# A change to a kernel

A Trainium2 kernel in raw Bass. Each change is traced through the code before it is run; then its result is given, and at the end why.

## The inputs

The reference program's inputs, by name, type and shape:

~~~text
L0_attn_x: float32 [8, 512, 128]
L0_attn_wq1: float32 [64, 64]
L0_attn_bq1: float32 [64]
L0_attn_wk1: float32 [64, 64]
L0_attn_bk1: float32 [64]
L0_attn_wv1: float32 [64, 64]
L0_attn_bv1: float32 [64]
L0_attn_wo1: float32 [64, 64]
L0_attn_bo1: float32 [64]
L0_attn_wq2: float32 [64, 64]
L0_attn_bq2: float32 [64]
L0_attn_wk2: float32 [64, 64]
L0_attn_bk2: float32 [64]
L0_attn_wv2: float32 [64, 64]
L0_attn_bv2: float32 [64]
L0_attn_wo2: float32 [64, 64]
L0_attn_bo2: float32 [64]
L0_attn_g1: float32 [64]
L0_attn_be1: float32 [64]
L0_attn_g2: float32 [64]
L0_attn_be2: float32 [64]
L0_attn_w_ff1: float32 [512, 128]
L0_attn_b_ff1: float32 [512]
L0_attn_w_ff2: float32 [128, 512]
L0_attn_b_ff2: float32 [128]
L0_attn_g_ff: float32 [128]
L0_attn_be_ff: float32 [128]
L0_ffn_Wg: float32 [128, 16]
L0_ffn_w1: float32 [16, 128, 512]
L0_ffn_w2: float32 [16, 512, 128]
L1_attn_Wq: float32 [128, 128]
L1_attn_Wk: float32 [128, 128]
L1_attn_Wv: float32 [128, 128]
L1_attn_Wo: float32 [128, 128]
L1_ffn_gate_w: float32 [8, 128]
L1_ffn_gate_b: float32 [8]
L1_ffn_w0: float32 [8, 256, 128]
L1_ffn_b0: float32 [8, 256]
L1_ffn_w1: float32 [8, 256, 128]
L1_ffn_b1: float32 [8, 256]
L1_ffn_w2: float32 [8, 128, 256]
L1_ffn_b2: float32 [8, 128]
~~~

## The kernel

This version passes the check below. Parts that the changes do not touch are left out, as marked.

~~~python
import math
from contextlib import ExitStack
import numpy as np
import concourse.bass as bass
from concourse import mybir
F32, BF16 = mybir.dt.float32, mybir.dt.bfloat16
U32, I32 = mybir.dt.uint32, mybir.dt.int32
ALU = mybir.AluOpType
ACT = mybir.ActivationFunctionType
AX = mybir.AxisListType
P = 128
NB, S, D = 8, 512, 128
QT = S // P
NT = NB * QT
# ... lines 15 to 17 left out
STRIP = 64
PARTS = 6
ROW_ALIBI = PARTS * HD
ROW_SHIFT = ROW_ALIBI + 3
ROW_END = ROW_SHIFT + 2
VW = 32
SCALE = 1.0 / math.sqrt(HD)
EPS = 1e-5
MASK = -1.0e30
BIG = 3.0e38
E0, F0 = 16, 512
CAP = NB * S // E0
FC0 = F0 // P
E1, F1, TOP = 8, 256, 2
FC1 = F1 // P
SLOTS1 = 2 * P
CT1 = SLOTS1 // P
TILES1 = NB * S * TOP // SLOTS1 + E1
FILLS = NB * S // SLOTS1
PACK1 = 2 * F1 + FC1 * D + 2 * FC1 + D
C_IDENT = 0
C_HOLT = C_IDENT + P
N_HOLT = QT * (QT + 1) // 2
C_BEFORE = C_HOLT + N_HOLT * P
C_MASK_QK = C_BEFORE + P
C_MASK_KQ = C_MASK_QK + P
C_EXP0 = C_MASK_KQ + P
C_EXP1 = C_EXP0 + E0
C_FILL = C_EXP1 + E1
C_DUMP = C_FILL + FILLS
C_TILE = C_DUMP + NT
C_END = C_TILE + TILES1
def holt_block(st, tt):
    return st * QT - st * (st - 1) // 2 + tt - st
def constants():
    c = np.zeros((P, C_END), np.float32)
    n = np.arange(P)
    c[:, C_IDENT:C_IDENT + P] = np.eye(P)
    c[:, C_BEFORE:C_BEFORE + P] = n[:, None] < n[None, :]
    row, col = n[:, None] % STRIP, n[None, :STRIP]
    c[:, C_MASK_QK:C_MASK_QK + P] = np.where(n[None, :] > n[:, None], MASK, 0)
    c[:, C_MASK_KQ:C_MASK_KQ + STRIP] = MASK
    c[:, C_MASK_KQ + STRIP:C_MASK_KQ + P] = np.where(col < row, MASK, 0)
    c[:, C_EXP0:C_EXP0 + E0] = np.arange(E0) - E0
    c[:, C_EXP1:C_EXP1 + E1] = np.arange(E1) - E1
    c[:, C_FILL:C_FILL + FILLS] = SLOTS1 * np.arange(FILLS)
    c[:, C_DUMP:C_DUMP + NT] = E0 * CAP + P * np.arange(NT)[None, :] + n[:, None]
    c[:, C_TILE:C_TILE + TILES1] = np.arange(TILES1)
    alpha, beta = 0.1, 0.1
    level, trend = np.zeros(S), np.zeros(S)
    level[0] = 1.0
    rows = [level]
    for t in range(1, S):
        x = np.zeros(S)
        x[t] = 1.0
        new = alpha * x + (1 - alpha) * (level + trend)
        trend = beta * (new - level) + (1 - beta) * trend
        level = new
        rows.append(level)
    holt = np.stack(rows, 1)
    for st in range(QT):
        for tt in range(st, QT):
            at = C_HOLT + holt_block(st, tt) * P
            c[:, at:at + P] = holt[st * P:(st + 1) * P, tt * P:(tt + 1) * P]
    return c
def alibi():
    base = 2.0 ** (-8.0 / H)
    slopes = np.array([np.float32(base ** i) for i in range(1, H + 1)], np.float32)
    order = [2 * g + j for j in range(2) for g in range(NG)]
    return (slopes[order][:, None] * (np.arange(S) - S // 2)[None, :].astype(np.float32)).astype(np.float32)
class Tally:
    def __init__(self, adds):
        self.adds, self.n = adds, {}
    def at(self, name):
        return self.n.get(name, 0)
    def step(self, step):
        for name, k in self.adds(step).items():
            self.n[name] = self.n.get(name, 0) + k
def wait(eng, sem, value):
    if value > 0:
# ... lines 98 to 104 stand in the diff
PLACES = 32
FROM_CHIP = 3
BANKS, RING, MAX_BANK, SUM_BANK, MISC_BANK = 8, 3, 3, 6, 7
MISC = {
    0: {0: [("zTa", 2)], 1: [("ln3a", -2), ("zT", 2)], 2: [("shift", 0, 1)], 3: [("ln3b", -2), ("norm", -1, QT - 1)], 4: [("q", 2)],
        5: [("onT", -1)], 6: [("k", 2)], 7: [("proj", -1)], 8: [("pmom", -1, 0), ("v", 1), ("load", 3)], 9: [("pmom", -1, 1), ("x2T", -2)],
        10: [("ln1", -1), ("z", 1)], 11: [("logits", -2)], 12: [("gather", -1), ("norm", 0, 0)], 16: [("yT", -1), ("fetch", 2, 0)],
        17: [("ff1", -1, 0)], 18: [("ff1", -1, 1)], 19: [("norm", 0, 1)], 20: [("ff1", -1, 2)], 21: [("ff1", -1, 3)],
        22: [("shift", 1, 0)], 23: [("gate", -1), ("ff2a", -1)], 24: [("ff2", -1)], 25: [("tanh", -1), ("fmom", -1, 0)], 26: [("fmom", -1, 1)],
        27: [("ln2", -1), ("norm", 0, 2), ("gz", -1)], 29: [("mix", -1)], 31: [("store", -1)]},
    1: {0: [("zT", 2)], 2: [("shift", 0, 1)], 4: [("norm", -1, QT - 1)], 6: [("q", 2)], 8: [("k", 2)], 9: [("onT", -1)],
        11: [("v", 1)], 13: [("norm", 0, 0)], 15: [("proj", -1)], 18: [("fetch", 2, 0)], 19: [("shift", 1, 0)], 21: [("norm", 0, 1)],
        29: [("norm", 0, 2)]},
}
LAST0 = {
    **MISC[0], 12: [("gather", -1)], 16: [("fetch", 2, 0)], 17: [("yT", -1)], 18: [("ff1", -1, 0)], 19: [("ff1", -1, 1)], 20: [("ff1", -1, 2)], 21: [("ff1", -1, 3)],
    27: [("ln2", -1), ("gz", -1)], 30: [("mix", -1)],
}
NEXT1 = {
    **MISC[0], 1: [], 2: [("ln3a", -2)], 3: [("ln3b", -2)], 9: [], 11: [], 6: [("x2T", -2)], 7: [("logits", -2)],
}
def mixed(d, load, *at):
    places = {}
    for place, name in zip((load, *at), ("loadx", "gather", "gate", "tanh", "gz", "mix", "store")):
        if place is not None:
            places.setdefault(place, []).append((name, d))
    return places
def merged(*tables):
    places = {}
    for table in tables:
        for place, steps in table.items():
            places.setdefault(place, []).extend(steps)
    return places
def sends(lo, *places):
    table = {}
    for t, place in enumerate(places, lo):
        table.setdefault(place, []).append(("send", 0, t))
    return table
def routed(g, choose, count, ends, slots, weigh, table):
    return merged(*({place: [("choose", 0, (g, part))]} for part, place in enumerate(choose)), {count: [("count", 0, g), ("place", 0, (g, 0))]},
                  {ends: [("place", 0, (g, 1))]}, {slots: [("place", 0, (g, 2))]}, {weigh: [("weigh", 0, g)]}, {table: [("place", 0, (g, 3))]})
EXTRA = {
    -2: {5: [("rstd0", 0, 2)], 7: [("rstd0", 0, 3)], **{8 + i: [("gates", 0, i)] for i in range(NB + 1)}},
    -1: {0: [("choose0", 0, 0)], 2: [("choose0", 0, 1)], 4: [("count0", 0)], 5: [("scan0", 0), ("wide", 0)], 9: [("fold", 0)], 14: [("slots0", 0)], 17: [("weigh0", 0)],
         18: [("send0", 0, 0)], 24: [("send0", 0, 1)]},
    0: {8: [("send0", 0, 2)], 16: [("send0", 0, 3)], 26: [("positions", 0)]},
    2: {24: [("masks", 0)]},
    NB - 3: routed(0, (13, 15, 18, 21), 25, 29, 30, 28, 31),
# ... lines 153 to 161 stand in the diff
    if layer == 0:
        (quad, kt), c = divmod(i // 4, QT), i % 4
        return c % 2, (), [(2 * quad + c // 2, kt, 0, S, 0)]
    quad, e = divmod(i, 10)
    slot, j = 2 * quad + e % 4 // 2, e % 2
    if e < 4:
        return j, (0,), [(slot, 0, 0, S, 0)]
    if e < 8:
        return j, (0, 3), [(slot, 1, P, S, 0), (slot, 3, 3 * P, S, 3 * P)]
    return j, (0, 2), [(2 * quad + k, 2, 2 * P, S, 2 * P * k) for k in range(2)]
def max_unit(i, layer):
    half, r = divmod(i, UNITS[layer] // 2)
    if layer == 0:
        slot, r = divmod(r, 2 * QT)
        return half, 1 - r % 2, [(QT * half + slot, r // 2, 0, S, 0)]
    quad, e = divmod(r, 10)
    j, first = 1 - e % 2, QT * half + 2 * quad
    slot = first + e % 4 // 2
    if e < 4:
        return half, j, [(slot, 3, 0, S, 0)]
    if e < 8:
        return half, j, [(slot, 2, 0, 3 * P, 0), (slot, 0, 0, P, 3 * P)]
    return half, j, [(first + k, 1, 0, 2 * P, 2 * P * k) for k in range(2)]
def sums_of(layer):
    if layer == 0:
        return {4 * g + 3: g for g in range(H)}
    return {10 * u + last: 3 * u + k for u in range(QUADS) for k, last in enumerate((3, 7, 9))}
def ends_quad(group, layer):
    return (group + 1) % (QT if layer == 0 else 3) == 0
def plan(b):
    def live(d):
        return 0 <= b + d < STREAM
    def layer(d):
        return min(b + d, STREAM - 1) // NB
    steps = []
    def add(name, d, arg=0):
        steps.append((name, d, arg, layer(d)))
    def misc(place):
        for k in range(2):
            for step in ({NB: LAST0, ROUTE1: NEXT1}.get(b, MISC[0]) if k == 0 else MISC[1]).get(place, []):
                if not live(step[1]) or layer(step[1]) != k or step[0] == "load" and b + step[1] < FROM_CHIP:
                    continue
                if step[0] == "fetch":
                    fetch(*step[1:])
                else:
                    add(*step)
        for step in EXTRA.get(b, {}).get(place, []):
            add(*step)
    def fetch(d, half):
        add("fetch", d, (half, NB <= b + d < NB + 2))
    def total(d, group, late):
        add("sum", d, (group, late))
        if not late and ends_quad(group, layer(d)):
            add("take", d, group // (QT if layer(d) == 0 else 3))
    scores = UNITS[layer(0)] if live(0) else 0
    maxima = UNITS[layer(1)] if live(1) else 0
    units = max(scores, maxima)
    late = {}
    if live(-1):
        last = UNITS[layer(-1)]
        late = {at + RING - last: (-1, g) for at, g in sums_of(layer(-1)).items() if at + RING >= last}
    if live(0):
        late.update({at + RING: (0, g) for at, g in sums_of(layer(0)).items()})
    if live(1):
        fetch(1, 1)
    if b == -1:
        add("rest", 0)
    if live(-1) and layer(-1) == 0:
        add("loadx", -1)
    if b == STREAM:
        for at in sorted(late):
            add("sum", late[at][0], (late[at][1], RING - 1 - at))
        for name in ("tail_take", "tail_norm", "tail_turn", "tail_out"):
            for half in range(2):
                add(name, -1, half)
        return steps
    place = 0
    for u in range(units):
        si = u if u < scores else None
        mi = u * maxima // units if maxima and (u + 1) * maxima // units > u * maxima // units else None
        if maxima == units:
            mi = u
        steps.append(("unit", 0, (si, mi, layer(1)), layer(0)))
        if scores and u - 1 in late and ends_quad(late[u - 1][1], layer(late[u - 1][0])):
            d, g = late[u - 1]
            add("take", d, g // (QT if layer(d) == 0 else 3))
        if mi is not None and (mi + 1) % (maxima // 2) == 0:
# ... lines 249 to 255 stand in the diff
        misc(place)
        place += 1
    return steps
WORK = 18 * S
def adds(step):
    name, d, arg, layer = step
    both = {"misc": 1, "misc_free": 1}
    if name == "unit":
        return {**({"scores": 1, "probs": 1} if arg[0] is not None else {}), **({"max_in": 1, "max_out": 1} if arg[1] is not None else {})}
    if name == "fetch":
        return {f"strips{arg[0]}": 16 * (4 + 4 * arg[1])}
    table = {
        "load": {"z_in": 16}, "loadx": {"x_in": 16}, "sum": {"summed": 1}, "take": {"taken": 1},
        "norm": {**both, "dve": 1}, "zTa": {}, "zT": both,
        "q": {**both, "split": 1, "pool": 3, "q_out": 16 * PARTS}, "k": {**both, "split": 1, "pool": 3, "k_out": 16 * PARTS},
        "v": both, "z": both, "shift": {**both, "shift_in": 64}, "minus": {"dve": 1, "minus": 1},
        "onT": both, "yT": both, "ff1": both, "x2T": both, "logits": both,
        "proj": both, "pmom": {"dve": 1, **({"moments": 1, "rstd": 1, "pool": 1} if arg == 1 else {})},
        "fmom": {"dve": 1, **({"moments": 1, "rstd": 1, "pool": 1} if arg == 1 else {})},
        "ln1": {"pool": 3, "y": 1, "yb": 1}, "ff2a": {},
        "ff2": both,
        "ln2": {"pool": 2, "s": 1}, "gather": {"rows": 16 * QT * (1 if layer == 0 else TOP)},
        "gate": {"gate_in": 1, "pool": 0 if layer == 0 else 1}, "tanh": {"gate_tanh": 1}, "gz": {"gate_out": 1},
        "mix": {"pool": 1, "x2": 1}, "store": {"x2_out": 16}, "tail_take": {"tail_taken": 1},
        "tail_norm": {"tail_norm_in": 1, "tail_norm": 1, "dve": 1}, "tail_turn": {"tail_turn_in": 1, "tail_turn": 1},
        "tail_out": {"tail_out_in": 1, "tail_free": 1, "x2": 1, "x2_out": 16},
        "ln3a": {"dve": 1, "moments": 1, "rstd": 1, "pool": 1}, "ln3b": {"xn2": 1},
        "gates": {}, "rstd0": {}, "choose0": {}, "count0": {}, "scan0": {}, "slots0": {}, "weigh0": {}, "send0": {}, "wide": {}, "fold": both,
        "positions": {}, "masks": {}, "rest": {}, "choose": {}, "count": both, "place": {}, "weigh": {}, "send": {},
    }
    return table[name]
def batches():
    for b in range(-2, STREAM + 1):
        yield b, plan(b)
def columns(buf):
    at = [0]
    def take(n):
        at[0] += n
        return buf[:, at[0] - n:at[0]]
    return take
def attention(nc, const, psum, banks, strips, tokens, xn2, work, dram, weights, routes, out, setup_of, experts_of):
    with ExitStack() as ctx:
        def sb(name, shape, dt=F32):
            return ctx.enter_context(nc.sbuf_tensor(f"a_{name}", shape, dt))
        sems = {k: ctx.enter_context(nc.semaphore(f"a_{k}")) for k in (
            "z_in", "x_in", "scores", "probs", "summed", "taken", "misc", "misc_free", "split",
            "q_out", "k_out", "strips0", "strips1", "max_in", "max_out", "minus", "shift_in", "moments", "rstd",
            "y", "yb", "s", "rows", "gate_in", "gate_tanh", "gate_out",
            "x2", "x2_out", "xn2", "dve", "pool", "tail_taken", "tail_norm_in", "tail_norm", "tail_turn_in", "tail_turn", "tail_out_in", "tail_free")}
        ps_sum, ps_misc = banks[:, SUM_BANK, :], banks[:, MISC_BANK, :]
        q_strip, k_strip, v_aug = strips["q"], strips["k"], strips["v"]
        probs = [sb(f"probs{i}", [P, 4, S]) for i in range(2)]
        probs_c = sb("probs_c", [P, 4, S // 2])
        z_in, z_T = sb("z_in", [P, QT, D]), [sb(f"z_T{i}", [P, S]) for i in range(2)]
        whole = {k: sb(f"{k}_whole", [P, S]) for k in "qk"}
        parts = {k: sb(f"{k}_parts", [P, 3, S], BF16) for k in "qk"}
        rest = sb("rest", [P, S])
        neg_max = sb("neg_max", [P, 2, QT, NG])
        masked = sb("masked", [P, 2, S], BF16)
        minus = sb("minus", [P, QT, 2 * NG], BF16)
        shift = sb("shift", [2 * NG, S], BF16)
        o_strip = [sb(f"o_strip{i}", [P, S]) for i in range(2)]
        o_norm = [sb(f"o_norm{i}", [P, QT, D]) for i in range(2)]
        o_den = sb("o_den", [P, QT, 4])
        o_T = sb("o_T", [P, S])
        resid = [sb(f"resid{i}", [P, QT, D]) for i in range(3)]
        z, e_out, gz, sg, *others = (tokens[:, QT * i:QT * (i + 1), :] for i in range(NB))
        gathered = (others[:1], others[:TOP])
        y0, y1, y2 = others[1:]
        z_both = others[TOP:]
        take = columns(work)
        x_in, x2, s0_out, y3, y, yb, t0, t1, t2 = (take(S).rearrange("p (t d) -> p t d", t=QT) for _ in range(9))
        y_T, xn2_T, hid = take(S), take(S), take(FC0 * S).rearrange("p (c n) -> p c n", c=FC0)
        s1_out = resid
        norms = {k: (sb(f"{k}_stats", [P, n, 6]), sb(f"{k}_moments", [P, n, 2]), sb(f"{k}_veps", [P, n]), sb(f"{k}_rstd", [P, n]))
                 for k, n in (("pmom", 2 * QT), ("fmom", QT), ("ln3a", QT))}
        w_of = weights["by_layer"]
        w_ff1, w_ff2, b_ff1, bo, g12, be12, b_ff2, g_ff, be_ff, wg, bg = (weights[k] for k in (
            "w_ff1", "w_ff2", "b_ff1", "bo", "g12", "be12", "b_ff2", "g_ff", "be_ff", "gate_w1", "gate_b1"))
        bqk = {"q": weights["bqs"], "k": weights["bk"]}
        ident, ident_bf = const["ident"], const["ident_bf"]
        def by_batch(ap):
            return ap.rearrange("(b t p) d -> b p t d", b=NB, p=P)
        z_src = by_batch(dram["xn"])
        x_src = (by_batch(dram["x"]), by_batch(dram["x2"]))
        x_dst = (by_batch(dram["x2"]), by_batch(out))
# ... lines 342 to 344 left out
        routed = ((experts0_sems["placed"], 1, experts0_sems["weighed"], 3),
                  (experts1_sems["slots"], len(GROUPS1), experts1_sems["weighed"], 3 * len(GROUPS1)))
        with nc.Block() as block:
            @block.sync
            def _(sp):
                n = Tally(adds)
                setup["load_sync"](sp)
                for b, steps in batches():
# ... lines 353 to 356 left out
                    if b == MIX1:
                        experts1["tiles_sync"](sp)
                    for step in steps:
                        name, d, arg, layer = step
                        at = b + d - NB * layer
# ... lines 362 to 369 left out
                        if name == "loadx":
                            wait(sp, sems["x2"], n.at("x2"))
# ... lines 372 to 381 left out
                        if name == "fetch":
# ... lines 383 to 386 left out
                            wait(sp, sems["scores"], n.at("scores"))
# ... lines 388 to 409 left out
                        if name == "tail_out":
                            wait(sp, sems["x2"], n.at("x2") + 1)
                            sp.dma_start(x_dst[layer][at][:, 2 * arg:2 * arg + 2, :], x2[:, 2 * arg:2 * arg + 2, :]).then_inc(sems["x2_out"], 16)
                        if name == "store":
                            wait(sp, sems["x2"], n.at("x2"))
                            sp.dma_start(x_dst[layer][at], x2[:]).then_inc(sems["x2_out"], 16)
# ... lines 416 to 418 left out
            def _(pe):
# ... lines 420 to 437 left out
                for b, steps in batches():
# ... lines 439 to 442 left out
                    if b == NB - 1:
                        setup["masks_ready"](pe)
                    if b == 1 or b == MIX1:
# ... lines 446 to 449 left out
                    for step in steps:
# ... lines 451 to 453 left out
                        if name == "unit":
                            si, mi, max_layer = arg
                            q_now, k_now, q_next, k_next = q_strip[par], k_strip[par], q_strip[1 - par], k_strip[1 - par]
                            sbank, mbank = banks[:, n.at("scores") % RING, :], banks[:, MAX_BANK + n.at("max_in") % RING, :]
                            js, masked_s, score_pieces = score_unit(si, layer) if si is not None else (0, (), [])
                            half, jm, max_pieces = max_unit(mi, max_layer) if mi is not None else (0, 1, [])
                            def score_piece(i):
# ... lines 461 to 463 left out
                                if i == len(score_pieces) - 1 and not masked_s:
                                    mm.then_inc(sems["scores"], 1)
# ... lines 466 to 471 left out
                            if si is not None:
                                if si % (UNITS[layer] // 2) == 0:
                                    wait(pe, sems["shift_in"], n.at("shift_in"))
                                wait(pe, sems["probs"], n.at("probs") - (RING - 1))
                            if mi is not None:
                                if mi % (UNITS[max_layer] // 2) == 0:
# ... lines 478 to 486 left out
                            for i in range(2):
                                if masked_s:
                                    mm = mask_piece(sbank, masked_s, js, 1 - i, i == 1)
                                    mm.then_inc(sems["scores"], 1) if i == 1 else None
# ... lines 491 to 534 left out
                        if name == "zT" and layer == 1:
                            wait(pe, sems["xn2"], b + d - NB + 1)
                            claim()
                            for t in range(QT):
                                mm = pe.transpose(ps_misc[:, t * P:(t + 1) * P], xn2[:, QT * (b + d - NB) + t, :], ident[:])
# ... lines 540 to 612 left out
                            claim()
                            for t in range(QT):
                                mm = pe.transpose(ps_misc[:, t * P:(t + 1) * P], xn2[:, QT * (b + d) + t, :], ident[:])
                            mm.then_inc(sems["misc"], 1)
                        if name == "logits":
                            claim()
                            for t in range(QT):
                                mm = pe.matmul(ps_misc[:, t * E1:(t + 1) * E1], xn2_T[:, t * P:(t + 1) * P], wg[:], start=True, stop=True)
                            mm.then_inc(sems["misc"], 1)
                        n.step(step)
            @block.scalar
            def _(act):
                n = Tally(adds)
                setup["load_scalar"](act)
                for b, steps in batches():
                    if b == 0:
                        wait(act, experts0_sems["placed"], 1)
                        wait(act, experts0_sems["weighed"], 3)
                        setup["weights_ready"](act)
                    if b == 1:
                        experts0["tiles_scalar"](act)
                    if b == MIX1:
                        experts1["tiles_scalar"](act)
                    for step in steps:
                        name, d, arg, layer = step
                        at = b + d - NB * layer
                        causal, par = layer == 1, (b + d) % 2
                        if name == "unit" and arg[0] is not None:
                            si = arg[0]
                            bank = banks[:, n.at("scores") % RING, :]
                            e = si % 10
                            if si % 4 == 0 if layer == 0 else e in (0, 4, 8):
                                wait(act, sems["summed"], n.at("summed"))
                            wait(act, sems["scores"], n.at("scores") + 1)
                            if layer == 0:
                                act.activation(probs[si // 4 % 2][:, si % 4, :], bank, ACT.Exp).then_inc(sems["probs"], 1)
                            elif e < 8:
                                act.activation(probs[e // 4][:, e % 4, :], bank, ACT.Exp).then_inc(sems["probs"], 1)
                            else:
                                act.activation(probs_c[:, e - 8:4:2, :], bank.rearrange("p (k n) -> p k n", k=2), ACT.Exp).then_inc(sems["probs"], 1)
                        if name == "take":
                            wait(act, sems["summed"], n.at("summed"))
                            act.activation(o_strip[arg % 2][:], ps_sum, ACT.Copy).then_inc(sems["taken"], 1)
                        if name == "tail_take":
                            wait(act, sems["summed"], n.at("summed"))
                            part = slice(2 * P * arg, 2 * P * (arg + 1))
                            act.activation(o_strip[(QT - 1) % 2][:, part], ps_sum[:, part], ACT.Copy).then_inc(sems["tail_taken"], 1)
                        if name == "tail_turn":
                            wait(act, sems["tail_turn_in"], n.at("tail_turn_in") + 1)
                            part = slice(2 * P * arg, 2 * P * (arg + 1))
                            act.activation(o_T[:, part], banks[:, 2 + arg, part], ACT.Copy).then_inc(sems["tail_turn"], 1)
                        if name in ("zT", "onT", "yT", "x2T"):
                            wait(act, sems["misc"], n.at("misc") + 1)
                            dst = {"zT": z_T[par], "onT": o_T, "yT": y_T, "x2T": xn2_T}[name]
                            act.activation(dst[:], ps_misc, ACT.Copy).then_inc(sems["misc_free"], 1)
                        if name == "shift":
                            wait(act, sems["misc"], n.at("misc") + 1)
                            wait(act, sems["shift_in"], n.at("shift_in"))
                            act.activation(shift[:], ps_misc[0:2 * NG, :], ACT.Copy).then_inc(sems["misc_free"], 1)
                        if name == "gates":
                            setup["gates_scalar"](act, arg)
                        if name == "count0":
                            experts0["route_scalar"](act)
                            experts0["count_scalar"](act)
                        if name == "v":
                            if b + d <= 1:
                                setup["values_ready"](act)
                            wait(act, sems["misc"], n.at("misc") + 1)
                            wait(act, sems["summed"], n.at("summed"))
                            act.activation(v_aug[par][:, :, :, 0:HD], ps_misc.rearrange("p (t h v) -> p t h v", t=QT, h=H),
                                           ACT.Copy).then_inc(sems["misc_free"], 1)
                        if name in ("q", "k"):
                            if b + d == 0:
                                setup["bias_ready"](act)
                            wait(act, sems["misc"], n.at("misc") + 1)
                            wait(act, sems["split"], n.at("split") - 1)
                            act.activation(whole[name][:], ps_misc, ACT.Identity, bias=0.0 if causal else bqk[name][:, 0:1],
                                           scale=SCALE if name == "q" else 1.0).then_inc(sems["misc_free"], 1)
                        if name == "ff1":
                            wait(act, sems["misc"], n.at("misc") + 1)
# ... lines 693 to 699 stand in the diff
                            experts1["count_scalar"](act, arg).then_inc(sems["misc_free"], 1)
                            experts1["route_scalar"](act, arg)
                        if name == "tanh":
                            wait(act, sems["gate_in"], n.at("gate_in"))
                            act.activation(e_out[:], z[:], ACT.Tanh).then_inc(sems["gate_tanh"], 1)
                        n.step(step)
            @block.vector
            def _(dve):
                n = Tally(adds)
                linked = [0]
                def link(op):
                    linked[0] += 1
                    op.then_inc(sems["dve"], 1)
                    wait(dve, sems["dve"], n.at("dve") + linked[0])
                def moments_of(name, src, width, lo, hi):
                    v = src[:].rearrange("p t d -> p (t d)")
                    stats, moments, _, _ = norms[name]
                    for i in range(lo, hi):
                        op = dve.bn_stats(stats[:, i, :], v[:, i * width:(i + 1) * width])
                    link(op)
                    for i in range(lo, hi):
                        op = dve.bn_aggr(moments[:, i, :], stats[:, i, :])
                    return op
                for b, steps in batches():
                    if b == -2:
                        setup["vector"](dve)
                    if b == 0:
                        setup["weights_ready"](dve)
                    if b == NB - 1:
                        setup["masks_ready"](dve)
                    if b == 1:
                        experts0["tiles_vector"](dve)
                    if b == MIX1:
                        experts1["tiles_vector"](dve)
                    for step in steps:
                        name, d, arg, layer = step
                        at = b + d - NB * layer
                        par = (b + d) % 2
                        linked[0] = 0
                        if name == "unit" and arg[1] is not None:
                            _, mi, max_layer = arg
                            bank = banks[:, MAX_BANK + n.at("max_in") % RING, :]
                            half, j, pieces = max_unit(mi, max_layer)
                            slot, qt, *_ = pieces[0]
                            hd, e = QT * j + slot % QT, mi % 10
                            wait(dve, sems["max_in"], n.at("max_in") + 1)
                            if max_layer == 0:
                                dve.tensor_reduce(neg_max[:, half, qt, hd:hd + 1], bank, AX.X, ALU.max, negate=True).then_inc(sems["max_out"], 1)
                            else:
                                wait(dve, sems["max_out"], n.at("max_out") - 1)
                                for i, (_, qt, lo, hi, at) in enumerate(pieces):
                                    best = neg_max[:, half, qt, hd + (i if e >= 8 else 0):hd + (i if e >= 8 else 0) + 1]
                                    op = dve.tensor_tensor_reduce(masked[:, n.at("max_in") % 2, at:at + hi - lo], bank[:, at:at + hi - lo],
                                                                  const["mask_wide"][:, S - (hi - lo):S], -1.0, BIG, ALU.add, ALU.min, best)
                                op.then_inc(sems["max_out"], 1)
                        if name == "choose0":
                            if arg == 0:
                                setup["logits_ready"](dve)
                            experts0["choose_vector"](dve, arg)
                        if name == "slots0":
                            experts0["slots_vector"](dve)
                        if name == "weigh0":
                            experts0["weigh_vector"](dve)
                        if name == "wide":
                            setup["wide_vector"](dve)
                        if name == "fold":
                            wait(dve, sems["misc"], n.at("misc") + 1)
                            dve.tensor_tensor(bo[:], ps_misc[:, 0:D], bo[:], ALU.add).then_inc(sems["misc_free"], 1)
                        if name == "masks":
                            setup["masks_vector"](dve)
                        if name == "minus":
                            wait(dve, sems["max_out"], n.at("max_out"))
                            wait(dve, sems["shift_in"], n.at("shift_in"))
                            best = neg_max[:, arg, :, :]
                            link(dve.tensor_copy(minus[:, :, 0:NG], best))
                            dve.tensor_tensor(minus[:, :, NG:2 * NG], best, minus[:, :, 0:NG], ALU.subtract).then_inc(sems["minus"], 1)
                        if name == "norm":
                            wait(dve, sems["misc"], n.at("misc") + 1)
                            v = ps_misc.rearrange("p (t c v) -> p t c v", t=QT, c=4)
                            link(dve.reciprocal(o_den[:], v[:, :, :, HD]))
# ... lines 780 to 810 left out
                        if name == "place" and arg[1] == 1:
                            experts1["tile_vector"](dve, arg[0])
                        if name == "place" and arg[1] == 3:
# ... lines 814 to 816 left out
                        if name == "gz":
                            wait(dve, sems["gate_tanh"], n.at("gate_tanh"))
                            dve.scalar_tensor_tensor(gz[:], e_out[:], 1.0, z[:], ALU.add, ALU.mult).then_inc(sems["gate_out"], 1)
# ... lines 820 to 828 left out
                        if name == "tail_out":
# ... lines 830 to 832 left out
                            if arg == 0:
                                wait(dve, sems["x2"], n.at("x2"))
                            dve.tensor_tensor(sg[:, tiles, :], banks[:, 4 + arg, :].rearrange("p (t d) -> p t d", t=QT)[:, tiles, :], gz[:, tiles, :],
# ... lines 836 to 840 left out
                            dve.tensor_tensor(x2[:, tiles, :], sg[:, tiles, :], x_in[:, tiles, :], ALU.add).then_inc(sems["x2"], 1)
                        if name == "ln3a":
                            wait(dve, sems["x2"], n.at("x2"))
                            moments_of("ln3a", x2, D, 0, QT).then_inc(sems["moments"], 1)
# ... lines 845 to 851 left out
            def _(pool):
# ... lines 853 to 866 left out
                for b, steps in batches():
# ... lines 868 to 871 left out
                    if b == MIX1:
                        experts1["done_pool"](pool)
                    for step in steps:
                        name, d, arg, layer = step
                        at = b + d - NB * layer
# ... lines 877 to 901 left out
                        if name == "ln2":
# ... lines 903 to 909 left out
                        if name == "ln3b":
                            _, moments, _, rstd = norms["ln3a"]
                            wait(pool, sems["rstd"], n.at("rstd"))
                            for t in range(QT):
                                op = pool.tensor_scalar(xn2[:, QT * at + t, :], x2[:, t, :], moments[:, t, 0:1], rstd[:, t:t + 1], ALU.subtract, ALU.mult)
                            op.then_inc(sems["xn2"], 1)
                        if name == "gather":
                            wait(pool, *routed[layer][0:2])
# ... lines 918 to 923 left out
                        if name == "gate":
                            wait(pool, sems["rows"], n.at("rows"))
                            wait(pool, *routed[layer][2:4])
# ... lines 927 to 944 left out
                        if name == "place" and arg[1] == 0:
                            wait(pool, sems["misc_free"], n.at("misc_free"))
                            experts1["scan_pool"](pool, arg[0])
                        if name == "place" and arg[1] == 2:
# ... lines 949 to 956 left out
                        if name == "mix":
                            wait(pool, sems["gate_out"], n.at("gate_out"))
                            wait(pool, sems["x2"], n.at("x2"))
# ... lines 960 to 965 left out
                            link(pool.tensor_tensor(sg[:], gz[:], (s0_out if layer == 0 else s1_out[at % 3])[:], ALU.mult))
                            pool.tensor_tensor(x2[:], sg[:], x_in[:], ALU.add).then_inc(sems["x2"], 1)
# ... lines 968 to 983 left out
def running_sums(pool, link, totals, before, run, pos):
    src, k, i = totals, 1, 0
    while k < NT:
# ... lines 987 to 1017 left out
def normalise0(nc, ctx, const, banks, strips, dram, w, tokens, work, logits, weights, loads):
# ... lines 1019 to 1023 left out
    sems = {k: ctx.enter_context(nc.semaphore(f"n0_{k}")) for k in names}
# ... lines 1025 to 1104 left out
    def gates_tensor(pe, s):
        if s < NB:
# ... lines 1107 to 1120 left out
    def gates_scalar(act, s):
        if s == NB:
            act.wait_ge(sems["scored"], NB)
# ... lines 1124 to 1180 left out
        dve.tensor_copy(const["before"][:], const["all"][:, C_BEFORE:C_BEFORE + P]).then_inc(sems["casts"], 1)
# ... lines 1182 to 1217 left out
    sems = {k: ctx.enter_context(nc.semaphore(f"m0_{k}")) for k in names}
# ... lines 1219 to 1367 left out
        dve.tensor_copy(route["at"][0][:], slot[:]).then_inc(sems["placed"], 1)
# ... lines 1369 to 1403 left out
def experts1(nc, ctx, xn_all, work, const, psum, dram, w, route):
# ... lines 1405 to 1409 left out
    sems = {k: ctx.enter_context(nc.semaphore(f"m1_{k}")) for k in names}
    ps_scores, ps_max, ps_sum, ps_misc = psum
    logits, weight, at = route["logits"], route["weight"], route["at"]
# ... lines 1413 to 1576 left out
    def scan_pool(pool, g):
        link = linking_pool(pool)
        n = GROUPS1[g][1] - GROUPS1[g][0]
        before, totals = (counts[:, i * width(g):(i + 1) * width(g)].rearrange(by_expert, e=E1) for i in range(2))
        src, k, i, at_g = totals, 1, 0, tiled(pos, g)
        while k < n:
# ... lines 1583 to 1594 left out
    def tile_vector(dve, g):
# ... lines 1596 to 1605 left out
        while k < E1:
# ... lines 1607 to 1688 left out
def build(nc, w, out):
    with ExitStack() as ctx:
# ... lines 1691 to 1698 left out
        dram = {
            "x": w["x"], "xn": scratch("xn", [NB * S, D]), "x2": scratch("x2", [NB * S, D]),
            **{k: [scratch(f"{k}_rows{i}", [2 * HD, PARTS, NG, S], BF16) for i in range(2)] for k in "qk"},
            "alibi": scratch("alibi_rows", [H, ROW_SHIFT - ROW_ALIBI, S], BF16),
            "sent0": scratch("sent0", [E0 * CAP + NB * S, D]), "made0": scratch("made0", [E0 * CAP, D]),
# ... lines 1704 to 1713 left out
        routes = [{"at": [sb(f"at{n}{i}", [P, NT], U32) for i in range(k)], "weight": [sb(f"weight{n}{i}", [P, NT]) for i in range(k)]}
                  for n, k in ((0, 1), (1, TOP))]
# ... lines 1716 to 1734 left out
def layout(v):
# ... lines 1736 to 1748 left out
    return {
        "x": f["L0_attn_x"].reshape(NB * S, D), "zeros": np.zeros((P, 1024), np.float32), "consts": constants(), "alibi": alibi(),
# ... lines 1751 to 1761 left out
def kernel(**inputs):
# ... lines 1763 to 1767 left out
    out = nc.dram_tensor("out", (NB * S, D), F32, kind="ExternalOutput").ap()
    build(nc, aps, out)
    r = run_bass_kernel_spmd(nc, [{f"in_{k}": a for k, a in arrays.items()}], core_ids=[0])
    return r.results[0]["out"].reshape(NB, S, D)
~~~

## The check

Each version is built for the chip and then run in the instruction-level simulator with its race detector on. The run must end, and the outputs must be finite and agree with the reference within bounds. A version can fail by a data race, a semaphore race, a deadlock, NaN or inf, wrong values, a read of memory that it has not written, or a refusal by the build. The simulator fills memory that was never written with NaN and refuses most reads of bytes that still belong to an earlier tile.

## Change 1, to the kernel above

~~~diff
--- before.py
+++ after.py
@@ -98,7 +98,7 @@
         eng.wait_ge(sem, value)
 STREAM = 2 * NB
 ROUTE1 = NB + 1
-MIX1 = NB + 2
+MIX1 = NB + 3
 GROUPS1 = ((0, 16), (16, 24), (24, NT))
 QUADS = H // 4
 UNITS = (H * QT, 10 * QUADS)
@@ -153,9 +153,12 @@
     NB - 2: sends(0, *4 * (0,), *4 * (13,), *4 * (30,)),
     NB - 1: merged(routed(1, (12, 13, 15, 16), 18, 21, 22, 23, 25), sends(12, *4 * (17,), *4 * (30,))),
     NB: sends(20, *4 * (18,)),
-    ROUTE1: merged(routed(2, (8, 9, 10, 11), 14, 17, 18, 20, 22), sends(24, *8 * (19,))),
-    **{MIX1 + i: mixed(-2, 8, 0, 18, 22, 24, 26, 28) for i in range(4)},
-    MIX1 + 4: merged(mixed(-2, 8, 0, 9, 13, 14, 15, 17), mixed(-1, 18, 10, 20, 26, 27, 28, 30)),
+    ROUTE1: routed(2, (9, 11, 13, 15), 19, 22, 23, 24, 26),
+    ROUTE1 + 1: sends(24, *4 * (0,), *4 * (14,)),
+    MIX1: mixed(-3, 8, 0, 18, 22, 24, 26, 28),
+    MIX1 + 1: merged(mixed(-3, 8, 0, 16, 20, 22, 24, 26), mixed(-2, 27, 17)),
+    MIX1 + 2: merged(mixed(-3, None, None, 0, 4, 5, 7, 9), mixed(-2, 12, 10, 22, 26, 27, 29, 31)),
+    MIX1 + 3: merged(mixed(-2, 8, 0, 9, 13, 14, 15, 17), mixed(-1, 18, 10, 20, 26, 27, 28, 30)),
     STREAM - 1: merged(mixed(-1, 8, 0, 9, 13, 14, 18, 20), mixed(0, 21, 10, 20, 26, 27)),
 }
 def score_unit(i, layer):
@@ -249,7 +252,7 @@
             add("minus", 1, mi // (maxima // 2))
         if scores and u in late:
             total(*late[u], RING)
-        while place < PLACES and (place + 1) * units <= (u + 1) * PLACES:
+        while place < PLACES and (place + 1) * units <= (u + (2 if scores == maxima == UNITS[0] else 1)) * PLACES:
             misc(place)
             place += 1
     while place < PLACES:
@@ -693,7 +696,7 @@
                             act.activation(hid[:, arg, :], ps_misc, ACT.Relu, bias=b_ff1[:, arg:arg + 1]).then_inc(sems["misc_free"], 1)
                         if name == "proj" and layer == 1:
                             wait(act, sems["misc"], n.at("misc") + 1)
-                            wait(act, sems["x2"], NB + at - 2)
+                            wait(act, sems["x2"], NB + max(at - 2, min(at - 1, 0)))
                             act.activation(s1_out[at % 3][:].rearrange("p t d -> p (t d)"), ps_misc, ACT.Copy).then_inc(sems["misc_free"], 1)
                         if name == "count":
                             wait(act, sems["misc"], n.at("misc") + 1)
~~~

### Trace

1. The hunks.
- `MIX1` goes from 10 to 11 (NB = 8). It keys `experts1["tiles_sync"]`, `tiles_scalar`, `tiles_vector`, `done_pool`, the PE branch `b == 1 or b == MIX1`, and the `EXTRA` entries.
- `EXTRA`: routing of group 2 at b = 9 moves to later places, sends 24..31 move to b = 10, and the layer-1 mix schedule covers b = 11..14. It touches `x_in`, `x2`, `gathered`, `z`, `e_out`, `gz`, `sg`, `s1_out` and the semaphores x_in, rows, gate_in, gate_tanh, gate_out, x2, x2_out.
- The `while place` condition runs one unit ahead when `scores == maxima == UNITS[0]`.
- The ScalarE `proj` wait on `x2` becomes `NB + max(at - 2, min(at - 1, 0))` before the write of `s1_out[at % 3]`.

2. Which stream index (b + d) each mix step serves. Old: b = 10..13 with d = -2 served 8..11, b = 14 served 12 and 13, b = 15 served 14 and 15 (15 ends in the tail steps). New, in the order loadx, gather, gate, tanh, gz, mix, store:
- b = 11: index 8 at 8, 0, 18, 22, 24, 26, 28.
- b = 12: index 9 at 8, 0, 16, 20, 22, 24, 26. Index 10 has loadx 27 and gather 17 only.
- b = 13: index 10 has gate 0, tanh 4, gz 5, mix 7, store 9. Index 11 at 12, 10, 22, 26, 27, 29, 31.
- b = 14: indices 12 and 13 as before. b = 15 is unchanged.
Each index 8..15 is still mixed once and in order, so the `Tally` totals stay.

3. Does a loadx or gather overtake the previous user? b = 12: gather 10 at place 17 follows gate 9 at 16 on Pool. Loadx 10 at 27 has `wait(sp, sems["x2"], n.at("x2"))`, which counts mix 9 at 24, the last reader of `x_in`. b = 13: gather 11 at 10 follows gate 10 at 0 and mix 10 at 7, and loadx 11 at 12 follows mix 10. The b = 14 table already places gather at 10 directly behind gate at 9, the same shape as 17 behind 16. The gather's own buffer waits are left out (lines 918 to 923). Nothing printed is out of order.

4. The new wait values of `proj`, layer 1, at place 15 with d = -1, so index 8 + at runs in b = 9 + at. Each `mix` adds 1 to x2. The eight layer-0 mixes give 8, the last at b = 8 (`LAST0` place 30), and the mix of layer-1 batch m raises it to 9 + m.
- at = 0: max(-2, -1) = -1, value 7 (was 6).
- at = 1: max(-1, 0) = 0, value 8 (was 7).
- at = 2: max(0, 0) = 0, value 8 (same).
- at = 3: value 9. at = 4: 10. at = 5: 11. at = 6: 12.
The slot `at % 3` was last read by mix at - 3, whose completion is 9 + (at - 3) = NB + at - 2. The values from at = 3 up match that read.

5. Is each value produced by a step that comes earlier in the plan?
- at = 0 at b = 9 needs 7, and at = 1 at b = 10 and at = 2 at b = 11 need 8. All were reached by b = 8.
- at = 3 at b = 12 place 15 needs mix 0, at b = 11 place 26. Earlier.
- at = 4 at b = 13 place 15 needs mix 1, at b = 12 place 24. Earlier.
- at = 5 at b = 14 needs mix 2, at b = 13 place 7. Earlier.
- at = 6 at b = 15 needs mix 3, at b = 13 place 29. Earlier.
No wait points forward, so this hunk closes no cycle.

6. Can a stricter wait make a semaphore race? The increments of x2 come from Pool, and each mix starts with `wait(pool, sems["x2"], n.at("x2"))`, so they form a chain and every value has one increment that meets it. Values 7 and 8 are fixed points of that chain.

7. Is `s1_out` written before each mix reads it? Proj at runs at b = 9 + at, place 15. Mix 0, 1, 2 and 3 run at b = 11, 12, 13 (place 7) and 13 (place 29), against proj at b = 9, 10, 11, 12. Mix 4 at b = 14 place 15 reads the slot written at b = 13. At most three slots are live: at b = 12 place 15, proj 3 takes slot 0, already freed, while slots 1 and 2 await their mixes. `s1_out = resid`, and the layer-0 uses of `resid` end with proj of index 7 at b = 8 place 7, which the chain through ln2 to mix puts ahead of x2 = 8. The raised values for at = 0 and 1 only tighten that. The ring of three suffices.

8. The `x2` buffer across layers. `ln3a` and `ln3b` with d = -2 read `x2` for index 7 at b = 9, places 2 and 3. The first layer-1 mix overwrites it at b = 11 rather than b = 10, later than before. The layer-1 mix-to-store gaps are all 2 places. The wait on x2_out in mix is left out (lines 960 to 965); stores still alternate with mixes, so a tally wait counts the previous store.

9. Routing and sends. At b = 9: logits of index 7 at place 7, choose 9, 11, 13, 15, count and place 0 at 19, ends 22, slots 23, weigh 24, table 26. The order count, ends, slots, weigh, table equals that of group 1 (18, 21, 22, 23, 25) and of the old group 2. `count` claims the misc bank at 19, where layer-1 `shift` also stands. `misc` adds the table steps first and `EXTRA` after them, and every engine counts from the same list, so misc and misc_free stay paired. Sends 24..27 at b = 10 place 0 and 28..31 at place 14 follow slots at b = 9 place 23 and precede the experts block at the start of b = 11. They now follow weigh and table; the send code is left out. The number of sends is still 32.

10. The experts block at b = 11. It shares `work`, `psum` and `xn_all` with attention. The code is left out (lines 446 to 449 and 1413 onward). Between b = 10 and b = 11 only layer-1 attention steps and sends run, with no mix, so the boundary has the same kind of neighbours as the old one, except that `take`, `norm` and `proj` have advanced one batch.

11. The shifted places. The condition holds where b and b + 1 are both layer 0, b = 0..6, if UNITS[0] differs from UNITS[1]. H is left out; `neg_max` shape and `QT * half + slot` give H = 8, UNITS = (32, 20). With units = PLACES = 32, place p ran after unit p; now p ≤ u + 1, so places 0 and 1 follow unit 0 and place p follows unit p - 1.
- Late groups: sums at 3, 7, .., 31, plus RING 3. Group 7 of the previous batch is summed at u = 34 - 32 = 2 and taken during u = 3, before `misc`. `("norm", -1, 3)` at place 3 now runs after u = 2: after that sum, but ahead of the `take`.
- `ends_quad` for layer 0 is (g + 1) % 4 == 0, so g = 7 gives take 1 and g = 3 (sum at u = 18, take at u = 19) gives take 0.

12. A count disagrees: norm has arguments 0..3 at places 12, 19, 27 and 3, which implies four takes per batch, and `tail_take` uses `o_strip[(QT - 1) % 2]`. `score_unit` has `divmod(i // 4, QT)` with slots 2·quad + c // 2 and two j values, four heads per quad. With H = 16: UNITS = (64, 40), QUADS = 4, NG = 8, and `max_unit` slot = r // 8 in 0..3 per half, hd up to 7. This fits, and step 11's H = 8 is wrong.

13. Redone with units = 64: old, place p ran after u = 2p + 1; new, 64(p + 1) ≤ 32(u + 2) gives u = 2p. Quad-ending groups 3, 7, 11, 15 are summed at u = 18, 34, 50 and 2 of the next batch, with takes at u = 19, 35, 51, 3. Norms at places 12, 19, 27, 3 run after u = 24, 38, 54, 6, each behind its take. `minus` for half 0 is added at u = 31 and `("shift", 1, 0)` at place 22 runs at u = 44. Half 1's minus comes at u = 63, and its shift at place 2 (u = 4) precedes use at si = 32. `fetch` of d = 2, half 0, at place 16 now runs after u = 32; the scores of half 0 ended at u = 31. `v` at place 8 (u = 16) follows the late sum at u = 2. The order among places is unchanged.

14. Weighing. No wait points to a later step, the `s1_out` ring is respected, and the earlier places stay behind their producers. The riskiest accesses are proj 3's write of slot 0, closed by `wait(act, sems["x2"], ...)` at value 9, and gather 10 right behind gate 9, whose waits are left out. The forecast is a pass, with a data race in left-out code as the remaining risk.

Verdict before the run: it passes the check (chance of passing: 72 in 100).

### Result

The version failed with a data race.

~~~text
RaceCondition: Single-core race (core 0)
WRITE(a_resid0) without proper synchronization with prior op READ(a_resid0) which is Pool instruction #548, but this WRITE is only synchronized with Pool instructions through #547.
Prior Instruction I-16650 :  PL TensorTensor wait:S[a_misc_free]>=224 out=[dt.float32@tokens_set+1536:[[4096, 128], [1, 512]]] in=[dt.float32@tokens_set+1024:[[4096, 128], [1, 512]], dt.float32@a_resid0_set:[[512, 128], [1, 512]]] op=AluOpType.mult  update:S[a_pool]++1
Current Instruction I-11348 : ACT Activation wait:S[a_x2]>=9 out=[dt.float32@a_resid0_set:[[512, 128], [1, 512]]] in=[dt.float32@ps_banks_set+3584:[[4096, 128], [1, 512]], 0, 1, 0] func=ActivationFunctionType.Copy  update:S[a_misc_free]++1
~~~

## Trying a fix

The prior read of `a_resid0`, Pool #548, multiplies `gz` by `s1_out[0]` into `sg`: mix at = 0. The ACT write waiting for x2 >= 9 is layer-1 `proj` at = 3. Step 4 counts eight layer-0 mixes, but `LAST0` inherits place 29 from `MISC[0]` and adds place 30, both `("mix", -1)`. Batch 7 is mixed twice, so x2 is already 9 and mix 0 raises it to 10. The old value 9 was equally short; moving that mix from b = 10 place 28 to b = 11 place 26 likely removed a covering `split` wait, leaving ACT synchronized only through #547. The changed line must count mix at - 3. `n.at("x2")` counts all earlier mixes, duplicates included, and names no later step. No other printed x2 wait uses a fixed count.

~~~diff
--- before.py
+++ after.py
@@ -697,5 +697,5 @@
                         if name == "proj" and layer == 1:
                             wait(act, sems["misc"], n.at("misc") + 1)
-                            wait(act, sems["x2"], NB + max(at - 2, min(at - 1, 0)))
+                            wait(act, sems["x2"], n.at("x2"))
                             act.activation(s1_out[at % 3][:].rearrange("p t d -> p (t d)"), ps_misc, ACT.Copy).then_inc(sems["misc_free"], 1)
                         if name == "count":
~~~

At b = 12 place 15 the tally is 10, which only mix 0's final add reaches; that add follows the linked read. Later projections likewise count mix at - 3 or a newer one. Every counted mix stands earlier in the plan, so the wait should close no cycle. The extra strictness at b = 13 counts mix 2 at place 7. A second race in the left-out gather or gate waits, hidden until now, remains the main risk. Chance of passing: 77 in 100.

The patched version passed the check.

The pass confirms that counting every earlier mix closes the race; the patched version was not run on a chip. It cures with more order than needed: at = 4, 5 and 6 wait for one, one and two mixes beyond at - 3. "b = 10 place 28" is false: the mix stood at place 26; 28 was the store. The `split` explanation guessed at left-out lines. `LAST0` place 29 still duplicates the mix.

## Why change 1 failed

The deciding rule comes from the code: where a hand-written semaphore constant alone guards a buffer, it must be at least the count that the semaphore reaches once the guarded read has ended, counted in the expanded plan. Before the change the same short value was likely covered by `tanh` at b = 11, place 22, whose `gate_in` wait follows a gate behind mix 0; that increment is left out. The Trainium skill, "Trainium Architecture — The Big Picture", states that engines synchronise only through semaphores, so a chip has the same hazard.

The trace in hindsight. Step 4 went wrong: "The eight layer-0 mixes give 8, the last at b = 8 (`LAST0` place 30)". It assumed that the entry at 30 moved the mix. `NEXT1` empties moved places with `1: []`, `9: []` and `11: []`, while `LAST0` leaves 29 alone. "Raises it to 9 + m" should read 10 + m, and "The values from at = 3 up match that read" falls: each is one below the end of mix at - 3.

Step 5's pairings are therefore one short: 9 needs no layer-1 mix, 10 only mix 0. Step 7's "slot 0, already freed" and step 14's "the `s1_out` ring is respected" and "closed by ... value 9" are false. For at = 4, 5 and 6 a later gate and `tanh` likely still covered the gap in the failing version. Step 8's "stores still alternate with mixes" fails at b = 8, and step 6 omits the VectorE `tail_out` increments of `x2`. The patched version takes the count from the plan and so needs none of this arithmetic.

To carry over. When a schedule change moves a buffer's reader closer to its next writer and the guarding wait is a hand-written constant rather than a `Tally` value, count the increments from the fully expanded tables, including entries inherited through `**`. Then check whether the old order rested on another wait that the change has moved.
